# A change to a kernel

A Trainium2 kernel in raw Bass. Each change is traced through the code before it is run; then its result is given, and at the end why.

## The inputs

From the reference program:

~~~python
kernel_name = 'mk_macaron_d2_jaxref_r8_14e3b7'
~~~

The reference program's inputs, by name, type and shape:

~~~text
L0_attn_hidden_states: float32 [4, 512, 128]
L0_attn_attention_mask: float32 [4, 128]
L0_attn_rel_embeddings: float32 [64, 128]
L0_attn_Wq: float32 [128, 128]
L0_attn_bq: float32 [128]
L0_attn_Wk: float32 [128, 128]
L0_attn_bk: float32 [128]
L0_attn_Wv: float32 [128, 128]
L0_attn_bv: float32 [128]
L0_attn_Wo: float32 [128, 128]
L0_attn_bo: float32 [128]
L0_attn_ln_scale: float32 [128]
L0_attn_ln_bias: float32 [128]
L0_ffn_switch_w: float32 [128, 8]
L0_ffn_switch_b: float32 [8]
L0_ffn_w1: float32 [8, 128, 512]
L0_ffn_b1: float32 [8, 512]
L0_ffn_w2: float32 [8, 512, 128]
L0_ffn_b2: float32 [8, 128]
L1_attn_Wk: float32 [128, 128]
L1_attn_bk: float32 [128]
L1_attn_Wq: float32 [128, 128]
L1_attn_bq: float32 [128]
L1_attn_Wv: float32 [128, 128]
L1_attn_bv: float32 [128]
L1_attn_Wp: float32 [128, 128]
L1_attn_bp: float32 [128]
L1_ffn_signatures_raw: float32 [64, 128]
L1_ffn_knot_values: float32 [8]
L1_ffn_temperature: float32 [1]
L1_ffn_compress_w1: float32 [128, 32]
L1_ffn_compress_b1: float32 [32]
L1_ffn_compress_w2: float32 [32, 2]
L1_ffn_compress_b2: float32 [2]
L1_ffn_spline_w1: float32 [64, 2, 16]
L1_ffn_spline_b1: float32 [64, 16]
L1_ffn_spline_w2: float32 [64, 16, 1]
L1_ffn_spline_b2: float32 [64, 1]
L1_ffn_directions: float32 [64, 128]
L1_ffn_norm_gamma: float32 [128]
L1_ffn_norm_beta: float32 [128]
L1_ffn_output_scale: float32 [1]
~~~

## The kernel

This version passes the check below. Parts that the changes do not touch are left out, as marked.

~~~python
from contextlib import ExitStack, contextmanager
import numpy as np
import concourse.bass as bass
from concourse import mybir
F32 = mybir.dt.float32
BF16 = mybir.dt.bfloat16
I32 = mybir.dt.int32
ALU = mybir.AluOpType
ACT = mybir.ActivationFunctionType
AX = mybir.AxisListType
P = 128
B, S, D = 4, 512, 128
STACKS = 2
TILES = B * S // P
# ... lines 15 to 37 left out
KNOTS, GRID, COMP = 8, 16, 32
# ... lines 39 to 41 left out
HEADS, DH = 16, 8
BUCKETS, MAX_REL = 32, 64
NB = S // 64
WIN = 192
GROUP = 4
GROUPS = HEADS // GROUP
T4 = S // P
# ... lines 49 to 63 left out
    runs = []
# ... lines 65 to 71 left out
FAR_POS, NEAR_POS = RIGHT_ROWS[0], LEFT_ROWS[0]
# ... lines 73 to 82 left out
NARROW = 128
RIGHT_ROW = ROW_OF[FAR_POS]
assert LEFT_ROWS[0] == LEFT_ROWS[1] and RIGHT_ROWS[0] == RIGHT_ROWS[1]
TABLE_CHUNKS = 4
CHUNK = TABLE_ROWS // TABLE_CHUNKS
assert CHUNK * TABLE_CHUNKS == TABLE_ROWS and CHUNK % HEADS == 0 and CHUNK <= P
BATCH_CHUNKS = 2 * (TABLE_CHUNKS + 1)
# ... lines 90 to 97 left out
KEY_START = (64, 64, 32, 0)
# ... lines 99 to 108 left out
    for later, first, quads in ((1, 2, [-4, -4, 0, 1, 3, 4]), (2, 0, range(10, 18)), (3, 0, range(24, 32))):
        for place, quad in enumerate(quads):
# ... lines 111 to 127 left out
def attention_dram(nc):
    def dram(n, shape, dt=F32):
# ... lines 130 to 138 left out
def clear_semaphores(nc, sems):
# ... lines 140 to 142 left out
    with nc.Block() as block:
        @block.sync
        def _(sp):
            for first, end in zip(starts, ends):
                sp.sem_clear(range(first, end))
def constants_phase(nc, ctx, x, x_dram, xs_dram, switch):
    def sb(n, shape, dt=F32):
        return ctx.enter_context(nc.sbuf_tensor(f"c_{n}", shape, dt))
# ... lines 151 to 221 left out
    def done(instruction):
        count[0] += 1
        instruction.then_inc(sem, 1)
        engine.wait_ge(sem, count[0])
    return done
def ffn_phase(nc, kept, name, x, arrivals, consts, w, scratch_dram, aside=None, late=None, closing=None, opening=None):
    c = consts
    xs_dram, ys_dram = scratch_dram
    with ExitStack() as ctx:
        own_sems = []
        def sb(n, shape, dt=F32):
            return ctx.enter_context(nc.sbuf_tensor(f"{name}_{n}", shape, dt))
        def ps(n, shape, dt=F32):
            return ctx.enter_context(nc.psum_tensor(f"{name}_{n}", shape, dt))
        def sem(n):
            own_sems.append((opening.ctx if opening else ctx).enter_context(nc.semaphore(f"{name}_{n}")))
            return own_sems[-1]
        def soft_dma_sem(n):
            return kept.enter_context(nc.semaphore(f"{name}_{n}"))
# ... lines 241 to 268 left out
        gate = sb("gate", [P, TILES])
        half_gate = opening.half_gate if opening else sb("half_gate", [P, TILES])
        marks = sb("marks", [P, TILES, EXPERTS])
        first = sb("first", [P, TILES])
# ... lines 273 to 275 left out
        place = sb("place", [P, TILES, EXPERTS])
# ... lines 277 to 284 left out
        before = sb("before", [P, EXPERTS, EXPERTS])
# ... lines 286 to 298 left out
        yg = opening.yg if opening else sb("yg", [P, TILES, D])
# ... lines 300 to 328 left out
        gathered = [sem(f"gathered{b}") for b in range(B)]
# ... lines 330 to 338 left out
        def load_results(queue, first, end):
            for j in range(UNROLL):
                queue.wait_ge(ys_out[j], 16 * len(range(j, ALL_SLOTS, UNROLL)))
            for b in range(first, end):
                queue.dma_start(yg[:, 4 * b:4 * b + 4, :], ys_dram[512 * b:512 * b + 512, :].rearrange("(t p) d -> p t d", p=P))\
                    .then_inc(gathered[b], 16)
        with nc.Block(no_gpsimd_drain=True) as block:
            @block.sync
            def _(sp):
# ... lines 348 to 369 left out
                def load_tokens(s, row):
# ... lines 371 to 378 left out
                    sp.dma_start(xs[:, j, 0:XS_COLS], xs_dram[bass.ds(row_of(row), P), :]).then_inc(xs_in[j], 16)
# ... lines 380 to 443 left out
            def _(act):
# ... lines 445 to 457 left out
                def normalise(g):
                    act.wait_ge(mean_ready, g + 1 if closing else g - 1)
                    for t in range(4 * g, 4 * g + 4):
                        nc.scalar.activation(xn[:, t, 0:D], x[:, t, :], ACT.Identity, bias=newton[:, 6, t:t + 1],
                                             scale=newton[:, 5, t:t + 1]).then_inc(xn_ready, 1)
# ... lines 463 to 509 left out
                for e in range(EXPERTS):
                    end = act.value_load(blank_i[0:1, 0, e:e + 1], min_val=0, max_val=XS_ROWS - P)
                    act.dma_start(xs_dram[bass.ds(end, P), :], c["blank"][:, e, 0:XS_COLS]).then_inc(blanked[e], 16)
# ... lines 513 to 543 left out
            def _(dve):
                done = chain_on(dve, chain)
                def statistics(g):
                    if arrivals:
                        dve.wait_ge(arrivals[0][g], 16)
                    for t in range(4 * g, 4 * g + 4):
                        last = dve.bn_stats(stats[:, t, :], x[:, t, :])
                    done(last)
                    for t in range(4 * g, 4 * g + 4):
                        last = dve.bn_aggr(mv[:, t, :], stats[:, t, :])
                    last.then_inc(var_ready, 1)
# ... lines 555 to 564 left out
                def normalise(g):
                    refine(g)
                    for t in range(4 * g, 4 * g + 4):
                        dve.tensor_scalar(xn[:, t, 0:D], x[:, t, :], mv[:, t, 0:1], newton[:, 5, t:t + 1],
                                          ALU.subtract, ALU.mult).then_inc(xn_ready, 1)
# ... lines 570 to 736 left out
                for b in range(0 if opening else B):
                    dve.wait_ge(gathered[b], 16)
                    for t in range(4 * b, 4 * b + 4):
                        dve.scalar_tensor_tensor(x[:, t, :], yg[:, t, :], half_gate[:, t:t + 1], x[:, t, :], ALU.mult, ALU.add)
            @block.tensor
            def _(pe):
# ... lines 743 to 753 left out
                def count(g):
# ... lines 755 to 757 left out
                    tiles = slice(4 * g, 4 * g + 4)
                    pe.matmul(ps_rank(g)[:, 0:4, :], c["earlier_b"][:, :], onehot_b[:, tiles, :], start=True, stop=False,
                              skip_group_check=True)
                    for k in range(4):
                        last = pe.matmul(ps_rank(g)[:, k + 1:5, :], c["ones_b"][:, :],
                                         onehot_b[:, 4 * g + k:4 * g + k + 1, :].broadcast_to((P, 4 - k, EXPERTS)),
# ... lines 764 to 860 left out
class AttentionWeights:
    LOADS = 8
    BLOCK_STORES = 2 * STACKS + 2
    SCALE = 1.0 / float(np.sqrt(np.float32(DH * 3)))
    def __init__(self, nc, ctx, name, consts, w, dram):
        self.nc, self.name, self.w, self.dram, self.ident = nc, name, w, dram, consts["ident"]
        self.own_sems = []
        def sb(n, shape):
            return ctx.enter_context(nc.sbuf_tensor(f"{name}_{n}", shape, F32))
        def sem(n):
            self.own_sems.append(ctx.enter_context(nc.semaphore(f"{name}_{n}")))
            return self.own_sems[-1]
        self.wext, self.row_bias = sb("wext", [P, 2, EXT]), sb("row_bias", [P, BATCH_CHUNKS])
# ... lines 874 to 880 left out
    def scratch(self):
        with ExitStack() as ctx:
            def sb(n, shape):
                return ctx.enter_context(self.nc.sbuf_tensor(f"{self.name}_{n}", shape, F32))
# ... lines 885 to 898 left out
    def store_blocks(self, sp, n):
        b, side = divmod(n, 2)
        dst = bass.AP(self.dram["stack"][side].tensor, MARGIN + (b * HEADS * 32 + 8) * FAR_PITCH,
                      [(32 * FAR_PITCH, HEADS), (FAR_PITCH, 24), (1, S)])
        src = bass.AP(self.w["block_rows"].tensor, side * 24 * S, [(0, HEADS), (S, 24), (1, S)])
        sp.dma_start(dst, src).then_inc(self.blocks_out, 16)
    def store_edges(self, sp):
        plain = self.w["block_rows"].tensor
        for side in range(2):
            gaps = TABLE_CHUNKS + 1
            sp.dma_start(bass.AP(self.dram["tab"][side].tensor, 0, [(CHUNK_SPAN, gaps), (TAB_SPAN, B), (1, MARGIN)]),
                         bass.AP(plain, 0, [(0, gaps), (0, B), (1, MARGIN)])).then_inc(self.blocks_out, 16)
# ... lines 911 to 928 left out
    def multiply_bias(self, pe):
        pe.wait_ge(self.wext_ready, 2)
        for m in range(BATCH_CHUNKS):
# ... lines 932 to 942 left out
    def shift_positions(self, dve):
        near = self.pos[:, NEAR_POS:NEAR_POS + 1]
        dve.wait_ge(self.pos_scaled, 1)
        dve.tensor_tensor(self.b_far[:, :], self.b_qk[:, :], near.broadcast_to((P, 2)), ALU.add)
        dve.tensor_scalar(self.shifted[:, :], self.pos[:, :], near, self.SCALE, ALU.subtract, ALU.mult).then_inc(self.pos_scaled, 1)
    def spread_positions(self, dve):
        dve.wait_ge(self.pos_scaled, 2)
        for side, rows_ in enumerate((Q_ROWS, K_ROWS)):
            n0 = 0
            while n0 < NP_:
                n = next((n for n in range(n0 + 1, NP_) if rows_[n] != rows_[n - 1] + 1), NP_) - n0
                if side == 0 or rows_[n0:n0 + n] != Q_ROWS[n0:n0 + n]:
                    wide = (P, n, HEADS)
                    last = dve.tensor_tensor(self.pext[:, side, n0 * HEADS:(n0 + n) * HEADS].rearrange("p (r h) -> p r h", h=HEADS),
                                             self.shifted[:, rows_[n0]:rows_[n0] + n].unsqueeze(2).broadcast_to(wide),
                                             self.own_head[:, :].unsqueeze(1).broadcast_to(wide), ALU.mult)
# ... lines 959 to 978 left out
    def copy_bias(self, act):
        act.wait_ge(self.bias_psum, 1)
        self.nc.scalar.copy(self.row_bias[:, :], self.ps[:, 0, 0:BATCH_CHUNKS]).then_inc(self.wext_ready, 1)
def chunk_at(cn):
    order = [side * (TABLE_CHUNKS + 1) + n for n in (*CHUNK_ORDER, TABLE_CHUNKS) for side in range(2)]
    return order[cn % BATCH_CHUNKS]
def chunk_rows(m):
    return CHUNK if m % (TABLE_CHUNKS + 1) < TABLE_CHUNKS else P
def chunk_place(dram, cn):
    b, (side, k) = cn // BATCH_CHUNKS, divmod(chunk_at(cn), TABLE_CHUNKS + 1)
    if k < TABLE_CHUNKS:
        return bass.AP(dram["tab"][side].tensor, row_address(b, k * ROWS_CHUNK), [(S, CHUNK), (1, S)])
    return bass.AP(dram["stack"][side].tensor, MARGIN + b % STACKS * HEADS * 32 * FAR_PITCH,
                   [(32 * FAR_PITCH, HEADS), (FAR_PITCH, DH), (1, S)])
class AttentionOpening:
    ROW_BUFS = 6
    def __init__(self, nc, ctx, kept, name, x, closing, aside, consts, dram):
        self.nc, self.x, self.xn, self.aside, self.c, self.dram = nc, x, closing.xn, aside, consts, dram
        self.ctx, self.own_sems = ctx, []
        def sb(n, shape, dt=F32):
            return ctx.enter_context(nc.sbuf_tensor(f"{name}_{n}", shape, dt))
        def sem(n):
            self.own_sems.append(ctx.enter_context(nc.semaphore(f"{name}_{n}")))
            return self.own_sems[-1]
        self.token_i = sb("token_i", [P, sum(e - a + EXPERTS - 1 for a, e, _ in PARTS_OF[2])], I32)
        self.yg = closing.heads[:, :, :, :].rearrange("p t g k -> p (t g k)").rearrange("p (t d) -> p t d", t=TILES)
        self.half_gate = sb("half_gate", [P, TILES])
# ... lines 1006 to 1010 left out
        self.xn_ready, self.xT_psum, self.xT_ready = sem("xn_ready"), sem("xT_psum"), sem("xT_ready")
        self.tab_psum, self.rows_ready = sem("tab_psum"), sem("rows_ready")
        self.rows_out = [sem(f"rows_out{k}") for k in range(self.ROW_BUFS)]
        self.gathered = [kept.enter_context(nc.semaphore(f"{name}_gathered{b}")) for b in range(B)]
        self.first_rows_in = [sem(f"first_rows_in{k}") for k in range(TABLE_CHUNKS)]
    def gather(self, queue, ys_dram, b):
        queue.dma_start(self.yg[:, T4 * b:T4 * b + T4, :], ys_dram[S * b:S * b + S, :].rearrange("(t p) d -> p t d", p=P))\
            .then_inc(self.gathered[b], 16)
    def add_results(self, dve, b):
        dve.wait_ge(self.gathered[b], 16)
        for t in range(T4 * b, T4 * b + T4):
            last = dve.scalar_tensor_tensor(self.x[:, t, :], self.yg[:, t, :], self.half_gate[:, t:t + 1], self.x[:, t, :],
                                            ALU.mult, ALU.add)
        return last
    def update(self, dve):
        self.done = chain_on(dve, self.chain)
        self.done(self.add_results(dve, 0))
# ... lines 1028 to 1036 left out
    def normalise(self, dve):
        done, newton, mv = self.done, self.newton, self.mv
        dve.wait_ge(self.std_ready, 1)
        done(dve.reciprocal(newton[:, 3, :], newton[:, 0, :]))
        done(dve.scalar_tensor_tensor(newton[:, 1, :], mv[:, :, 1], 1e-5, newton[:, 3, :], ALU.add, ALU.mult))
        done(dve.scalar_tensor_tensor(newton[:, 2, :], newton[:, 1, :], -0.5, newton[:, 3, :], ALU.mult, ALU.mult))
        done(dve.scalar_tensor_tensor(newton[:, 4, :], newton[:, 2, :], 1.5, newton[:, 3, :], ALU.add, ALU.mult))
        for t in range(T4):
            dve.tensor_scalar(self.xn[:, t, :], self.x[:, t, :], mv[:, t, 0:1], newton[:, 4, t:t + 1],
                              ALU.subtract, ALU.mult).then_inc(self.xn_ready, 1)
# ... lines 1047 to 1052 left out
    def copy_turned(self, act):
        act.wait_ge(self.xT_psum, 1)
        self.nc.scalar.copy(self.xnT[:, 0:T4, :].rearrange("p t q -> p (t q)"), self.aside.ps[:, 0, :]).then_inc(self.xT_ready, 1)
    def multiply(self, pe, cn):
        pe.wait_ge(self.xT_ready, 1)
# ... lines 1058 to 1071 left out
    def store_chunk(self, sp, cn):
        sp.wait_ge(self.rows_ready, cn + 1)
        sp.dma_start(chunk_place(self.dram, cn), self.rows[0:chunk_rows(chunk_at(cn)), cn % self.ROW_BUFS, :])\
            .then_inc(self.rows_out[cn % self.ROW_BUFS], 16)
    def load_rows(self, queue, place):
        pair, side = divmod(place, 2)
        k = CHUNK_ORDER[pair]
        queue.wait_ge(self.aside.blocks_out, 16 * self.aside.BLOCK_STORES)
        queue.wait_ge(self.rows_out[place % self.ROW_BUFS], 16 * (place // self.ROW_BUFS + 1))
        what, wide, first = ((self.rows_q, 64, 0), (self.rows_k, NARROW, KEY_START[k] - 64))[side]
        r, t = k * ROWS_CHUNK, what[:, :].tensor
        for half in range(2):
            queue.dma_start(bass.AP(t, half * t.shape[1] + r * wide, [(2 * t.shape[1], P // 2), (wide, ROWS_CHUNK), (1, wide)]),
                            bass.AP(self.dram["tab"][side].tensor, row_address(0, r) + first + half * HEADS // 2 * S,
                                    [(64, P // 2), (HEADS * S, ROWS_CHUNK), (1, wide)])).then_inc(self.first_rows_in[pair], 16)
class ClosingWeights:
    def __init__(self, nc, ctx, name, w):
        def sb(n):
            return ctx.enter_context(nc.sbuf_tensor(f"{name}_{n}", [P, D], F32))
# ... lines 1091 to 1098 left out
def relative_attend(nc, kept, name, x, xn, heads_out, consts, aside, opening, closing, dram, ys_dram):
# ... lines 1100 to 1102 left out
    with ExitStack() as ctx:
        own_sems = []
        def sb(n, shape, dt=F32):
            return ctx.enter_context(nc.sbuf_tensor(f"{name}_{n}", shape, dt))
        def ps(n, shape, dt=F32):
            return ctx.enter_context(nc.psum_tensor(f"{name}_{n}", shape, dt))
        def sem(n):
            own_sems.append(ctx.enter_context(nc.semaphore(f"{name}_{n}")))
            return own_sems[-1]
        GROUPS_ALL = B * GROUPS
        QUADS = GROUPS_ALL * T4
        SLOTS_ = 6
        ROW_BUFS = opening.ROW_BUFS
        EARLY = BATCH_CHUNKS + ROW_BUFS
        LATER = 2 * BATCH_CHUNKS
        LAST = 3 * BATCH_CHUNKS
# ... lines 1119 to 1121 left out
        v = sb("v", [P, TILES, HEADS, DH + 1])
        near = sb("near", [P, 64 * WIN])
# ... lines 1124 to 1133 left out
        ps_row = ps_t[:, 2, :, :].rearrange("p t q -> p (t q)")
        BANK_OF = (0, 1, 2, 0)
        filled, chain = sem("filled"), sem("chain")
# ... lines 1137 to 1146 stand in the diff
        bias_in = [sem(f"bias_in{t}") for t in range(T4)]
        scores_psum, neg_ready, prob_ready, turned_psum = (
            sem("scores_psum"), sem("neg_ready"), sem("prob_ready"), sem("turned_psum"))
# ... lines 1150 to 1152 left out
        def late_quad(cn):
            return cn - EARLY + 1 if cn < LAST else cn - LAST + (15 if cn < LAST + 2 * TABLE_CHUNKS else 16)
        late = {late_quad(cn): cn for cn in range(EARLY, B * BATCH_CHUNKS)}
        def view(what, offset, *dims):
            t = what[:, :].tensor
            return bass.AP(t, offset, [(t.shape[1], P), *dims])
        def half_view(what, half, offset, *dims):
            t = what[:, :].tensor
            return bass.AP(t, half * t.shape[1] + offset, [(2 * t.shape[1], P // 2), *dims])
        def near_build(engine, b, between):
            def arrived(pair):
                if b == 0:
                    engine.wait_ge(opening.first_rows_in[pair], 64)
                else:
                    engine.wait_ge(rows_in[pair], 32 * b)
            arrived(0)
            for a in range(0, 64, 16):
                c0 = a + 64 - RIGHT
                last = engine.tensor_tensor(
                    view(near, a * WIN + c0, (WIN, 16), (1, WIN - c0)), view(rows_q, RIGHT_ROW * 64 + a, (1, 16), (0, WIN - c0)),
                    view(rows_k, RIGHT_ROW * NARROW + c0 - NARROW_AT[RIGHT_ROW], (0, 16), (1, WIN - c0)), ALU.add)
            between(last)
            for pair in range(TABLE_CHUNKS):
                if pair:
                    arrived(pair)
                for d0, d1, pq, _ in RUNS_OF[pair]:
                    at, width, r = 64 - d1, d1 - d0 + 1, ROW_OF[pq]
                    last = engine.tensor_tensor(
                        view(near, at, (WIN + 1, 64), (1, width)), view(rows_q, r * 64, (1, 64), (0, width)),
                        view(rows_k, r * NARROW + at - NARROW_AT[r], (1, 64), (1, width)), ALU.add)
            return last
        with nc.Block() as block:
            @block.sync
            def _(sp):
                def store_chunk(cn):
                    b, (side, k) = cn // BATCH_CHUNKS, divmod(chunk_at(cn), TABLE_CHUNKS + 1)
                    if k == TABLE_CHUNKS and b >= STACKS:
                        last_group = GROUPS * (b - STACKS + 1) - 1
# ... lines 1191 to 1195 left out
                def load_q_rows(b, k, arrived):
                    r = k * ROWS_CHUNK
                    sp.dma_start(view(rows_q, r * 64, (64, ROWS_CHUNK), (1, 64)),
                                 bass.AP(dram["tab"][0].tensor, row_address(b, r),
                                         [(64, P), (HEADS * S, ROWS_CHUNK), (1, 64)])).then_inc(arrived, 16)
                def load_k_rows(b, k, arrived):
                    r = k * ROWS_CHUNK
                    sp.dma_start(view(rows_k, r * NARROW, (NARROW, ROWS_CHUNK), (1, NARROW)),
                                 bass.AP(dram["tab"][1].tensor, row_address(b, r) + KEY_START[k] - 64,
                                         [(64, P), (HEADS * S, ROWS_CHUNK), (1, NARROW)])).then_inc(arrived, 16)
                def wait_chunk(cn):
                    sp.wait_ge(rows_out[cn % ROW_BUFS], 16 * (cn // ROW_BUFS + 1))
                def load_rows(b, place):
# ... lines 1209 to 1218 stand in the diff
                                  [(32 * FAR_PITCH, HEADS), (FAR_PITCH + 64, 6), (1, FAR_LEN)])
                    src = bass.AP(dram["tab"][side].tensor, row_address(b, RIGHT_ROW) + col,
                                  [(S, HEADS), (64, 6), (1, FAR_LEN)])
                    sp.dma_start(dst, src).then_inc(far_out, 16)
                def load_tiles(n):
                    for side, dst in enumerate((qs, ks)):
                        src = bass.AP(dram["stack"][side].tensor, MARGIN + n % (STACKS * GROUPS) * GROUP * 32 * FAR_PITCH, [(FAR_PITCH, P), (1, S)])
                        sp.dma_start(dst[:, n % 2, :], src).then_inc(tiles_in[n % 2], 16)
                def load_bias(n, t):
                    for s in range(2):
                        src = bass.AP(dram["near"].tensor, n * GROUP * (NB * 64 * WIN) + (2 * t + s) * (64 * WIN),
# ... lines 1230 to 1237 left out
                for part in range(2):
                    wait_chunk(part)
                    store_far(0, part)
                closing.load(sp)
                wait_stored(BATCH_CHUNKS)
# ... lines 1243 to 1245 left out
                sp.wait_ge(near_dve, 1)
                store_first_near(0)
                sp.wait_ge(filled, 1)
# ... lines 1249 to 1260 stand in the diff
                        if n >= 2:
                            sp.wait_ge(scores_psum, 16 * (n - 1))
                        if g == 0:
                            sp.wait_ge(far_out, 32 * (b + 1))
                            wait_stored(BATCH_CHUNKS * (b + 1))
                        if n >= 2:
                            load_tiles(n)
# ... lines 1268 to 1275 stand in the diff
                        if n and T4 * (n - 1) + t in late:
                            store_chunk(late[T4 * (n - 1) + t])
                        for later, place in ROW_STEPS.get((n, t), ()):
                            if place == 0 and later > 1:
                                sp.wait_ge(near_pool, later - 1)
                            load_rows(later, place)
                        if g == 1 and t % 2 == 0 and b + 1 < B:
                            wait_chunk((b + 1) * BATCH_CHUNKS + t // 2)
                            store_far(b + 1, t // 2)
            @block.gpsimd
            def _(pool):
                def store_near(b, q0, q1):
                    part = 64 * WIN
                    own = [(part, P), (1, (q1 - q0) * WIN)]
                    pool.dma_start(bass.AP(dram["near"].tensor, b * P * part + q0 * WIN, own),
                                   bass.AP(near[:, :].tensor, q0 * WIN, own)).then_inc(near_out, 16)
                for a in range(0, 64, 16):
# ... lines 1293 to 1298 stand in the diff
                    steps += 1
                    last.then_inc(near_steps, 1)
# ... lines 1301 to 1308 stand in the diff
                        store_near(b, q0, q1)
                        pool.wait_ge(near_out, 16 * (len(LATER_PIECES) * (b - 1) + k + 1))
                full = (P, TILES, D)
# ... lines 1312 to 1314 left out
                pool.tensor_tensor(xn[:, :, :], xn[:, :, :], closing.bo[:, :].unsqueeze(1).broadcast_to(full), ALU.add).then_inc(closing.shifted, 1)
                pool.tensor_tensor(x[:, :, :], x[:, :, :], closing.ln_bias[:, :].unsqueeze(1).broadcast_to(full), ALU.add).then_inc(closing.shifted, 1)
            @block.scalar
            def _(act):
# ... lines 1319 to 1321 left out
                def copy_xT(g):
                    act.wait_ge(xT_psum, g + 1)
                    nc.scalar.copy(xnT[:, 4 * g:4 * g + 4, :], ps_t[:, g % 2, :, :]).then_inc(xT_ready, 1)
# ... lines 1325 to 1334 left out
                for cn in range(BATCH_CHUNKS, BATCH_CHUNKS + 2):
                    copy_rows(cn, ps_s[:, cn % 4, :])
                root(2, 2 * T4, TILES)
                for cn in range(BATCH_CHUNKS + 2, EARLY):
# ... lines 1339 to 1369 left out
            def _(dve):
                done = chain_on(dve, chain)
                def statistics(a, e):
                    for t in range(a, e):
                        last = dve.bn_stats(stats[:, t, :], x[:, t, :])
                    done(last)
                    for t in range(a, e):
                        last = dve.bn_aggr(mv[:, t, :], stats[:, t, :])
                    last.then_inc(var_ready, 1)
                def normalise(n, a, e):
                    dve.wait_ge(std_ready, n)
                    done(dve.reciprocal(rstd[:, a:e], newton[:, 0, a:e]))
                    done(dve.scalar_tensor_tensor(newton[:, 1, a:e], mv[:, a:e, 1], 1e-5, rstd[:, a:e], ALU.add, ALU.mult))
                    done(dve.scalar_tensor_tensor(newton[:, 2, a:e], newton[:, 1, a:e], -0.5, rstd[:, a:e], ALU.mult, ALU.mult))
                    done(dve.scalar_tensor_tensor(newton[:, 4, a:e], newton[:, 2, a:e], 1.5, rstd[:, a:e], ALU.add, ALU.mult))
                    for t in range(a, e):
                        dve.tensor_scalar(xn[:, t, :], x[:, t, :], mv[:, t, 0:1], newton[:, 4, t:t + 1],
                                          ALU.subtract, ALU.mult).then_inc(xn_ready, 1)
# ... lines 1388 to 1408 stand in the diff
                def add_terms(u):
                    n, t, j = u // 16, u // GROUP % T4, u % GROUP
                    k = u % SLOTS_
# ... lines 1412 to 1420 left out
                def close_heads(q):
# ... lines 1422 to 1424 left out
                    dve.reciprocal(rate[:, :], by_head[:, :, DH]).then_inc(rates_ready, 1)
                    dve.wait_ge(rates_ready, q + 1)
                    dve.tensor_tensor(heads_out[:, t, n, :].rearrange("p (j d) -> p j d", j=GROUP), by_head[:, :, 0:DH],
                                      rate[:, :].unsqueeze(2).broadcast_to((P, GROUP, DH)), ALU.mult).then_inc(heads_ready, 1)
                for q in range(QUADS + 4):
# ... lines 1430 to 1434 left out
                        add_terms(4 * q + 1)
                    if 3 <= q < QUADS + 3:
                        close_heads(q - 3)
# ... lines 1438 to 1443 stand in the diff
                    for k in range(4):
                        t = 4 * g + k
                        pe.wait_ge(xn_ready, t + 1)
                        if g == 3 and k == 0:
                            pe.wait_ge(xT_ready, 2)
                        last = pe.transpose(ps_t[:, g % 2, k, :], xn[:, t, :], ident[:, :])
                    last.then_inc(xT_psum, 1)
                def row_products(cn, bank):
                    b, m = cn // BATCH_CHUNKS, chunk_at(cn)
                    side, k = divmod(m, TABLE_CHUNKS + 1)
                    n = chunk_rows(m)
                    pe.matmul(bank[0:n, :], wext[:, side, k * CHUNK:k * CHUNK + n],
                              xnT[:, T4 * b:T4 * b + T4, :].rearrange("p t q -> p (t q)"), start=True, stop=True).then_inc(tab_psum, 1)
                def early(cn):
# ... lines 1458 to 1478 stand in the diff
                        pe.wait_ge(tiles_in[n % 2], 32 * (n // 2) + 32)
                    if q:
                        pe.wait_ge(neg_ready, 4 * q)
                    for j in range(GROUP):
                        r = slice(32 * j, 32 * j + 32)
# ... lines 1484 to 1497 left out
                def weigh(q):
                    n, t = divmod(q, T4)
                    b, g = divmod(n, GROUPS)
# ... lines 1501 to 1505 left out
                    for i in range(T4):
                        for j in range(GROUP):
                            last = pe.matmul(ps_c[32 * j:32 * j + DH + 1, :], v[:, T4 * b + i, GROUP * g + j, :],
                                             probT[:, q % 2, j, i, :], start=(i == 0), stop=(i == T4 - 1), tile_position=(0, 32 * j))
                    last.then_inc(weighed, 1)
                def turn_heads(q):
                    pe.wait_ge(headT_ready, q + 1)
                    pe.transpose(ps_g, headT[:, :], ident[:, :]).then_inc(heads_turned, 1)
# ... lines 1514 to 1519 stand in the diff
                        row_products(late[q], ps_row)
                    if 3 <= q:
                        turn_heads(q - 3)
# ... lines 1523 to 1528 left out
class AttentionClosing:
    def __init__(self, nc, ctx, name, x, consts, w):
        self.nc, self.name, self.x, self.c = nc, name, x, consts
        self.xn = ctx.enter_context(nc.sbuf_tensor(f"{name}_xn", [P, TILES, D], F32))
        self.heads = ctx.enter_context(nc.sbuf_tensor(f"{name}_heads", [P, T4, B * GROUPS, GROUP * DH], F32))
# ... lines 1534 to 1548 left out
    def tiles(self, b):
        return slice(T4 * b, T4 * b + T4)
    def turn(self, pe, b):
# ... lines 1552 to 1555 left out
        for t in range(T4):
            last = pe.transpose(self.psT[:, b % 2, t, :],
                                self.heads[:, t, b * GROUPS:(b + 1) * GROUPS, :].rearrange("p g k -> p (g k)"), self.c["ident"][:, :])
# ... lines 1559 to 1581 left out
        self.done = chain_on(dve, self.chain)
        dve.wait_ge(self.weights.shifted, 2)
    def combine(self, dve, b):
        done, ts = self.done, self.tiles(b)
        dve.wait_ge(self.y_psum, b + 1)
        add = dve.tensor_tensor(self.y[:, ts, :], self.y_banks[b % 2], self.xn[:, ts, :], ALU.add).then_inc(self.y_read, 1)
# ... lines 1588 to 1595 left out
        done, ts, newton, mv = self.done, self.tiles(b), self.newton, self.mv
# ... lines 1597 to 1602 left out
    def close(self, dve, b):
        done, ts, full = self.done, self.tiles(b), (P, T4, D)
        dve.wait_ge(self.scaled_ready, T4 * b + T4)
        done(dve.tensor_tensor(self.gained[:, ts, :], self.scaled[:, ts, :], self.weights.ln_scale[:, :].unsqueeze(1).broadcast_to(full), ALU.mult))
        done(dve.tensor_tensor(self.x[:, ts, :], self.gained[:, ts, :], self.x[:, ts, :], ALU.add))
class LayerOneWeights:
    def __init__(self, nc, ctx, name, consts, spline, causal):
        self.nc, self.ident, self.segment_ids = nc, consts["ident"], consts["segment_ids"]
        self.own_sems = []
        def sb(n, shape):
            return ctx.enter_context(nc.sbuf_tensor(f"{name}_{n}", shape, F32))
        def sem(n):
            self.own_sems.append(ctx.enter_context(nc.semaphore(f"{name}_{n}")))
            return self.own_sems[-1]
# ... lines 1617 to 1677 left out
    def shape(self, dve):
        done = chain_on(dve, self.chain)
# ... lines 1680 to 1689 left out
        for g in range(4):
            part = slice(COMP * g, COMP * g + COMP)
            dve.tensor_copy(self.cw2[part, g, :], self.cw2_in[part, :])
# ... lines 1693 to 1715 left out
class SplineOpening:
    HALF = TILES // 2
    def __init__(self, nc, ctx, kept, name, x, consts):
        self.nc, self.x, self.c = nc, x, consts
        def sb(n, shape):
            return ctx.enter_context(nc.sbuf_tensor(f"{name}_{n}", shape, F32))
        def sem(n):
            return kept.enter_context(nc.semaphore(f"{name}_{n}"))
# ... lines 1724 to 1727 left out
        self.done = None
# ... lines 1729 to 1731 left out
        def done(instruction):
            self.counted[0] += 1
            instruction.then_inc(self.chain, 1)
            dve.wait_ge(self.chain, self.counted[0])
        self.done = done
    def half_of(self, h):
        return slice(self.HALF * h, self.HALF * h + self.HALF)
    def statistics(self, dve, g):
        tiles = range(4 * g, 4 * g + 4)
        for t in tiles:
            last = dve.bn_stats(self.stats[:, t, :], self.x[:, t, :])
        self.done(last)
        for t in tiles:
            last = dve.bn_aggr(self.mv[:, t, :], self.stats[:, t, :])
        last.then_inc(self.var_ready, 1)
# ... lines 1747 to 1753 left out
        ts, newton, mv, done = self.half_of(h), self.newton, self.mv, self.done
# ... lines 1755 to 1773 left out
def spline_phase(nc, kept, name, x, consts, lw, opening, opened, out=None):
    c = consts
    HALF = TILES // 2
    N = HALF * 8
    with ExitStack() as ctx:
        def sb(n, shape, dt=F32):
            return ctx.enter_context(nc.sbuf_tensor(f"{name}_{n}", shape, dt))
        def sem(n):
            return kept.enter_context(nc.semaphore(f"{name}_{n}"))
# ... lines 1783 to 1790 left out
        best, marks, ranked, first = sb("best", [P, HALF]), sb("marks", [P, HALF, 8]), sb("ranked", [P, HALF, 8]), sb("first", [P, HALF])
# ... lines 1792 to 1817 left out
        def half_of(h):
            return slice(HALF * h, HALF * h + HALF)
        with nc.Block() as block:
# ... lines 1821 to 1829 left out
            def _(pool):
                for g in range(4):
                    if g == 3:
                        pool.wait_ge(opening.mean_ready, 2)
                    ts = slice(4 * g, 4 * g + 4)
                    pool.tensor_tensor(x_shifted[:, ts, :], x[:, ts, :], lw.beta[:, :].unsqueeze(1).broadcast_to((P, 4, D)), ALU.add)\
# ... lines 1836 to 1894 left out
            def _(dve):
                done = chain_on(dve, chain)
                flat, grid = (P, N), (P, HALF, GRID)
                def statistics(tiles, of, table, moments):
                    for t in tiles:
                        last = dve.bn_stats(table[:, t, :], of[:, t, :])
                    done(last)
                    for t in tiles:
                        last = dve.bn_aggr(moments[:, t, :], table[:, t, :])
                    return last
# ... lines 1905 to 1937 left out
                def mark_tiles(h):
                    four = (P, HALF, CLUSTERS, PER)
                    dve.tensor_tensor(tile_hot[:, half_of(h), :].rearrange("p t (c j) -> p t c j", c=CLUSTERS),
                                      chosen[:, 0, half_of(h), :].unsqueeze(3).broadcast_to(four),
                                      chosen[:, 1, half_of(h), :].unsqueeze(2).broadcast_to(four), ALU.mult).then_inc(hot_ready, 1)
                def magnitude(h):
                    ts = half_of(h)
                    def part(a, n):
# ... lines 1946 to 1954 left out
                def move_along(h):
# ... lines 1956 to 1959 left out
                    statistics(range(HALF * h, HALF * h + HALF), y, stats2, mv2).then_inc(var2_ready, 1)
# ... lines 1961 to 2082 left out
def causal_phase(nc, kept, name, x, consts, lw, opening):
    c = consts
    T = S // P
    with ExitStack() as ctx:
        def sb(n, shape, dt=F32):
            return ctx.enter_context(nc.sbuf_tensor(f"{name}_{n}", shape, dt))
        def ps(n, shape, dt=F32):
            return ctx.enter_context(nc.psum_tensor(f"{name}_{n}", shape, dt))
        def sem(n):
            return kept.enter_context(nc.semaphore(f"{name}_{n}"))
# ... lines 2093 to 2106 left out
        xn_by_dve, xn_by_act, xT_psum, xT_ready = sem("xn_by_dve"), sem("xn_by_act"), sem("xT_psum"), sem("xT_ready")
        kq_psum, kq_ready, v_psum, v_ready = sem("kq_psum"), sem("kq_ready"), sem("v_psum"), sem("v_ready")
# ... lines 2109 to 2114 left out
        with nc.Block() as block:
            @block.scalar
            def _(act):
# ... lines 2118 to 2122 left out
                def normalise(b):
                    act.wait_ge(mean_ready, b + 1)
                    for t in range(T * b, T * b + T):
                        nc.scalar.activation(xn[:, t, :], x[:, t, :], ACT.Identity, bias=newton[:, 6, t:t + 1],
                                             scale=newton[:, 5, t:t + 1]).then_inc(xn_by_act, 1)
                def copy_xT(b):
                    act.wait_ge(xT_psum, b + 1)
                    nc.scalar.copy(xnT[:, batch(b), :].rearrange("p t q -> p (t q)"), ps_turn[:, :]).then_inc(xT_ready, 1)
# ... lines 2131 to 2178 left out
            def _(dve):
                done = chain_on(dve, chain)
                def statistics(b):
                    for t in range(T * b, T * b + T):
                        last = dve.bn_stats(stats[:, t, :], x[:, t, :])
                    done(last)
                    for t in range(T * b, T * b + T):
                        last = dve.bn_aggr(mv[:, t, :], stats[:, t, :])
                    last.then_inc(var_ready, 1)
# ... lines 2188 to 2202 left out
                def bias_values(b):
# ... lines 2204 to 2206 left out
                    dve.tensor_tensor(v[:, b % 2, :, :], ps_turn[:, :].rearrange("p (t d) -> p t d", t=T),
                                      lw.b_v[:, :].unsqueeze(1).broadcast_to((P, T, D)), ALU.add).then_inc(v_ready, 1)
# ... lines 2209 to 2258 left out
            def _(pe):
                def turn(b):
                    if b:
                        pe.wait_ge(v_ready, b)
# ... lines 2263 to 2266 left out
                def keys_and_queries(b, n):
                    pe.wait_ge(xT_ready, b + 1)
# ... lines 2269 to 2274 left out
                def values(b):
                    pe.wait_ge(xT_ready, b + 1)
                    for t in range(T):
                        last = pe.matmul(ps_turn[:, t * D:(t + 1) * D], xnT[:, T * b + t, :], lw.w_v[:, :], start=True, stop=True)
                    last.then_inc(v_psum, 1)
# ... lines 2280 to 2286 left out
                def gather(b):
                    pe.wait_ge(v_ready, b + 1)
# ... lines 2289 to 2319 left out
def network(nc, inputs, out, tables):
# ... lines 2321 to 2325 left out
    with ExitStack() as ctx:
        x = ctx.enter_context(nc.sbuf_tensor("x_tokens", [P, TILES, D], F32))
        c, arrivals = constants_phase(nc, ctx, x, inputs["L0_attn_hidden_states"], sorted_tokens, weights("L0_ffn_"))
        attention_w, dram = weights("L0_attn_", "own_head", "block_rows"), attention_dram(nc)
# ... lines 2330 to 2339 left out
        with ExitStack() as spline_ctx:
            first = SplineOpening(nc, spline_ctx, ctx, "l1f0", x, c)
# ... lines 2342 to 2360 left out
~~~

## The check

Each version is built for the chip and then run in the instruction-level simulator with its race detector on. The run must end, and the outputs must be finite and agree with the reference within bounds. A version can fail by a data race, a semaphore race, a deadlock, NaN or inf, wrong values, a read of memory that it has not written, or a refusal by the build. The simulator fills memory that was never written with NaN and refuses most reads of bytes that still belong to an earlier tile. The race detector takes semaphore waits and drains, with what follows from them, as order. Queue order serves between TensorE's matmuls and transposes, except in the row-tile case below; on another engine it does not order a compute instruction's write after an earlier compute instruction's read, whatever the distance. It also counts as data races, when nothing orders them, two engines on one PSUM bank and 32-partition quadrant, reads included; two matmuls from different row tiles of one tiling mode into one bank and quadrant; and two Pool instructions in which different Q7 cores both read or both write the same 16 partitions, the cores being counted from each operand's start partition. A wait on an engine's compute instruction covers its earlier compute instructions. Most reads of SBUF or PSUM bytes last written under another tensor's name are refused, padding included.

## Change 1, to the kernel above

~~~diff
--- before.py
+++ after.py
@@ -1137,10 +1137,11 @@
         var_ready, std_ready = sem("var_ready"), sem("std_ready")
         xn_ready, xT_psum, xT_ready = opening.xn_ready, opening.xT_psum, opening.xT_ready
         v_psum, v_ready = sem("v_psum"), sem("v_ready")
+        results_added = sem("results_added")
         tab_psum, rows_ready, rows_out = opening.tab_psum, opening.rows_ready, opening.rows_out
         rows_in, far_out = [sem(f"rows_in{k}") for k in range(TABLE_CHUNKS)], sem("far_out")
         near_out = kept.enter_context(nc.semaphore(f"{name}_near_out"))
-        first_near_out = [sem(f"first_near_out{half}") for half in range(2)]
+        first_near_out = [sem(f"first_near_out{part}") for part in range(3)]
         near_cleared = sem("near_cleared")
         near_steps, near_dve, near_pool = sem("near_steps"), sem("near_dve"), sem("near_pool")
         tiles_in = [sem(f"tiles_in{k}") for k in range(2)]
@@ -1209,10 +1210,11 @@
                     pair, side = divmod(place, 2)
                     wait_chunk(b * BATCH_CHUNKS + place)
                     (load_q_rows, load_k_rows)[side](b, CHUNK_ORDER[pair], rows_in[pair])
-                def store_first_near(half):
+                def store_first_near(place):
                     part = 64 * WIN
-                    sp.dma_start(bass.AP(dram["near"].tensor, half * (P // 2) * part, [(part, P // 2), (1, part)]),
-                                 half_view(near, half, 0, (1, part))).then_inc(first_near_out[half], 16)
+                    half, first, n = ((0, 0, P // 4), (0, P // 4, P // 4), (1, 0, P // 2))[place]
+                    sp.dma_start(bass.AP(dram["near"].tensor, (half * (P // 2) + first) * part, [(part, n), (1, part)]),
+                                 bass.AP(near[:, :].tensor, (2 * first + half) * part, [(2 * part, n), (1, part)])).then_inc(first_near_out[place], 16)
                 def store_far(b, part):
                     side, first, col = ((0, 8, 64 - FAR_LEN), (1, 14, 128))[part]
                     dst = bass.AP(dram["stack"][side].tensor, MARGIN + (b % STACKS * HEADS * 32 + first) * FAR_PITCH + col,
@@ -1249,12 +1251,13 @@
                 sp.wait_ge(first_near_out[0], 16)
                 for t in range(T4):
                     load_bias(0, t)
+                store_first_near(1)
                 for cn in range(BATCH_CHUNKS, EARLY):
                     store_chunk(cn)
                 load_rows(1, 0)
                 load_rows(1, 1)
                 sp.wait_ge(bias_in[T4 - 1], 32)
-                store_first_near(1)
+                store_first_near(2)
                 for n in range(GROUPS_ALL):
                     b, g = divmod(n, GROUPS)
                     if n:
@@ -1268,8 +1271,8 @@
                     for t in range(T4):
                         if n:
                             sp.wait_ge(neg_ready, 16 * (n - 1) + 4 * (t + 1))
-                            if n == GROUPS // 2 and t == 0:
-                                sp.wait_ge(first_near_out[1], 16)
+                            if n in (1, GROUPS // 2) and t == 0:
+                                sp.wait_ge(first_near_out[n], 16)
                             elif g == 0 and t == 0:
                                 sp.wait_ge(near_out, 16 * len(LATER_PIECES) * b)
                             load_bias(n, t)
@@ -1293,6 +1296,8 @@
                     last = pool.memset(view(near, a * WIN, (WIN, 16), (1, a + 16 + 64 - LEFT)), 0.0)
                 last.then_inc(near_cleared, 1)
                 pool.memset(bias[:, :, :], 0.0).then_inc(filled, 1)
+                for b in range(1, B):
+                    opening.add_results(pool, b).then_inc(results_added, 1)
                 steps = 0
                 def between(last):
                     nonlocal steps
@@ -1301,8 +1306,8 @@
                     pool.wait_ge(near_steps, steps)
                 for b in range(1, B):
                     if b == 1:
-                        for half in range(2):
-                            pool.wait_ge(first_near_out[half], 16)
+                        for part in range(3):
+                            pool.wait_ge(first_near_out[part], 16)
                     near_build(pool, b, between).then_inc(near_pool, 1)
                     pool.wait_ge(near_pool, b)
                     for k, (q0, q1) in enumerate(LATER_PIECES):
@@ -1388,21 +1393,22 @@
                 def between(last):
                     done(last)
                     dve.wait_ge(near_cleared, 1)
-                near_build(dve, 0, between).then_inc(near_dve, 1)
-                done(opening.add_results(dve, 1))
-                statistics(T4, 2 * T4)
-                normalise(1, T4, 2 * T4)
-                opening.add_results(dve, 2)
-                done(opening.add_results(dve, 3))
-                statistics(2 * T4, TILES)
-                normalise(2, 2 * T4, TILES)
-                done(dve.memset(v[:, :, :, DH:], 1.0))
-                for b in range(B):
+                def keep_values(b):
                     dve.wait_ge(v_psum, b + 1)
                     dve.tensor_tensor(v[:, T4 * b:T4 * b + T4, :, 0:DH],
                                       (ps_cg[:, :], ps_row)[b % 2].rearrange("p (t h d) -> p t h d", t=T4, h=HEADS),
                                       bv[:, :].rearrange("p (h d) -> p h d", h=HEADS).unsqueeze(1).broadcast_to((P, T4, HEADS, DH)),
                                       ALU.add).then_inc(v_ready, 1)
+                done(dve.memset(v[:, :, :, DH:], 1.0))
+                near_build(dve, 0, between).then_inc(near_dve, 1)
+                dve.wait_ge(results_added, 1)
+                statistics(T4, 2 * T4)
+                keep_values(0)
+                normalise(1, T4, 2 * T4)
+                dve.wait_ge(results_added, B - 1)
+                statistics(2 * T4, TILES)
+                keep_values(1)
+                normalise(2, 2 * T4, TILES)
                 def copy_turned(u):
                     dve.wait_ge(turned_psum, u + 1)
                     dve.tensor_copy(probT[:, u // GROUP % 2, u % GROUP, :, :], ps_t[:, BANK_OF[u % GROUP], :, :]).then_inc(copied_dve, 1)
@@ -1438,6 +1444,9 @@
                     if q < QUADS:
                         add_terms(4 * q + 2)
                         add_terms(4 * q + 3)
+                    if q == 0:
+                        keep_values(2)
+                        keep_values(3)
             @block.tensor
             def _(pe):
                 def turn_tokens(g):
@@ -1458,21 +1467,19 @@
                     if cn >= BATCH_CHUNKS + 4:
                         pe.wait_ge(rows_ready, cn - 3)
                     row_products(cn, ps_s[:, cn % 4, :])
-                turn_tokens(1)
-                pe.wait_ge(xT_ready, 2)
-                for cn in range(BATCH_CHUNKS, EARLY):
-                    early(cn)
-                turn_tokens(2)
-                turn_tokens(3)
-                pe.wait_ge(xT_ready, 4)
-                for b in range(B):
+                def values(b):
+                    pe.wait_ge(xT_ready, b + 1)
                     if b >= 2:
                         pe.wait_ge(v_ready, b - 1)
                     for t in range(T4):
                         last = pe.matmul((ps_cg[:, :], ps_row)[b % 2][:, t * P:t * P + P], xnT[:, T4 * b + t, :], wv[:, :], start=True, stop=True)
                     last.then_inc(v_psum, 1)
+                values(0)
+                turn_tokens(1)
+                values(1)
+                for cn in range(BATCH_CHUNKS, EARLY):
+                    early(cn)
                 pe.wait_ge(rows_ready, EARLY)
-                pe.wait_ge(v_ready, B)
                 def score(q):
                     n, t = divmod(q, T4)
                     if t == 0:
@@ -1514,6 +1521,13 @@
                 for q in range(QUADS + 3):
                     if q < QUADS:
                         score(q)
+                    if q == 0:
+                        turn_tokens(2)
+                        turn_tokens(3)
+                        values(2)
+                        values(3)
+                    if q == 1:
+                        pe.wait_ge(v_ready, B)
                     if q in late:
                         if q >= 2:
                             pe.wait_ge(copied_dve, 2 * (q - 2) + 1)
~~~

### Trace

1. The hunks in order.
- 1137: new semaphore `results_added`; `first_near_out` grows from 2 to 3.
- 1209: `store_first_near` takes three pieces of `near`.
- 1249: SP issues piece 1 after the group 0 bias loads, and piece 2 later.
- 1268: SP waits for piece n at n = 1 and n = 2.
- 1293: Pool runs `add_results` for b = 1..3, touching `x`, `yg`, `half_gate`.
- 1301: Pool waits for three pieces before rewriting `near`.
- 1388: on DVE the `v` memset moves first, the adds leave, and `keep_values(0)`, `keep_values(1)` interleave with the statistics.
- 1438: `keep_values(2)`, `keep_values(3)` move to the end of DVE trip 0.
- 1458: PE runs `values(0)`, `turn_tokens(1)`, `values(1)`, then the early chunks.
- 1514: PE does turns 2, 3 and values 2, 3 after `score(0)`, and waits `v_ready` 4 at q = 1.

2. Are the three pieces the same bytes as the two halves? One row is `part` = 64·192 elements, also the row length of `near`. The old half 0 took SBUF partitions 0, 2, ..., 126 to DRAM rows 0..63. Place 0 has (0, 0, 32): partitions 0..62 even, rows 0..31. Place 1 has (0, 32, 32): the offset is `2 * first + half` = 64 rows, so partitions 64..126 even, rows 32..63. Place 2 has (1, 0, 64): partitions 1..127 odd, rows 64..127. The union is exact and nothing leaves the tensor. The partition step stays in dim 0, which the Trainium skill's DMA page requires of SBUF patterns.

3. Does each bias load have its rows? `load_bias` starts at `n * GROUP * (NB * 64 * WIN)`, 32 rows per n. Group 0 reads rows 0..31, after `sp.wait_ge(first_near_out[0], 16)`. Group 1 reads rows 32..63, and the test `n in (1, GROUPS // 2)` gives a wait on piece 1. Group 2 reads 64..95 behind piece 2; group 3 reads 96..127, after the same SP wait. From n = 4 the `elif` on `near_out` is unchanged. Each piece semaphore gets 16 from one DMA.

4. Can Pool overwrite `near` while a piece is still being read? Pool's b = 1 trip waits for `first_near_out[part]`, part 0..2, before `near_build`. Piece 2 is issued by SP after `bias_in[T4 - 1]` reaches 32 and behind the early chunk stores; Pool feeds that path by `near_cleared`, `filled` and `results_added` (up to 3). All three are incremented before Pool's wait for the pieces, and the adds wait only for `gathered`, which SP issues earlier, so no cycle arises.

5. Pool's adds. `scalar_tensor_tensor` takes `yg` and `x` tiles in SBUF, with `half_gate[:, t:t + 1]`, a [P, 1] scalar; no operand is in PSUM, the memory Pool cannot reach. The Trainium skill does not say outright whether this opcode is offered on Pool, which leaves some doubt. All operands start at partition 0, so each core stays in its own 16 partitions. The bytes of `yg` are under the `closing.heads` name and arrive by `gather`; `add_results` waits `gathered[b]` 16 on whichever engine it gets. `half_gate` comes from the earlier phase, across its Block boundary.

6. Who reads `x` after Pool? DVE waits `results_added` 1 before statistics of tiles 4..7, and `B - 1` = 3 before tiles 8..15. The increments come only from Pool, one per batch on the last of four instructions, and a wait covers earlier ones. Tiles of b = 2 written during the first statistics are not read there.

7. Could `heads` be written while Pool still reads `yg`, its alias? `close_heads` first runs at q = 3 on DVE, whose stream has passed the wait for 3. That orders it. Pool's later `x` plus `ln_bias` rereads `x` it wrote; its guarding waits are on left-out lines 1312 to 1314. The neighbouring `xn` add must follow PE's reads of `xn`, a chain through DVE back to `results_added`, but that wait is not printed.

8. DVE's first part. `done(dve.memset(v[:, :, :, DH:], 1.0))` counts in the same chain and waits for itself; columns 0:DH come from `keep_values`, disjoint. `near_build` waits `first_rows_in` and `near_cleared`, both independent of PE's new order. `statistics(T4, 2 * T4)` then signals ACT, and `keep_values(0)` needs `v_psum` 1.

9. PE's first part. `values(0)` waits `xT_ready` 1, given by `copy_turned` in the opening, and writes `ps_cg`. It depends on no DVE work of this block, so DVE's wait is met. `wv` and `bv` are loaded on lines left out; the old PE and DVE printed paths had no wait of their own for them either, so their arrival cannot be settled from the page. `turn_tokens(1)` waits `xn_ready` 5..8 from `normalise(1)`, and writes `ps_t` bank 1. `values(1)` waits `xT_ready` 2 and writes `ps_row`, `ps_t` bank 2.

10. Does a cycle close at `keep_values(1)`? DVE first runs `statistics(2 * T4, TILES)`, then waits `v_psum` 2. PE reaches that after ACT's `copy_xT(1)`, which needs turn 1, fed by `normalise(1)`, already done. ACT then copies chunks 10 and 11 and runs `root(2, ...)`, whose variance DVE has already signalled. PE's early 12 and 13 wait for nothing; 14 waits `rows_ready` 11 and 15 waits 12, met by those copies. `normalise(2)` thus gets `std_ready` 2. No cycle.

11. Trip 0. PE waits `rows_ready` 16, so all four `ps_s` banks are read, then `score(0)` writes them; `if q:` skips `neg_ready`. Then turn 2 writes `ps_t` bank 0, which no printed access in this block used before. Turn 3 rewrites bank 1 after `pe.wait_ge(xT_ready, 2)`. `values(2)` waits `xT_ready` 3 and `v_ready` 1, protecting `ps_cg`; `values(3)` waits 4 and 2, protecting `ps_row`. ACT's `copy_xT(2)` and `(3)` sit in left-out lines, in the passing code after `root(2, ...)`. DVE's `add_terms(0..3)` need `score(0)`, already issued ahead of the turns. Then `keep_values(2)` and `(3)` find `v_psum` 3 and 4.

12. Trip 1. `score(1)` waits `neg_ready` 4, incremented before `keep_values(2)`. Then `pe.wait_ge(v_ready, B)` holds PE until `ps_row` has been read for b = 3. The first late chunk is `late_quad(16)` = 1, and `row_products(late[1], ps_row)` stands below that wait. The q = 2 form, `copied_dve` 2·(q − 2) + 1 = 1, is unchanged and implies that quad 0 is turned in trip 1, hence also below the wait. Thus `ps_t` banks 0 and 1 are free too, since `values(3)` waited `xT_ready` 4. The last trips are untouched.

13. Was anything lost with the removed `pe.wait_ge(v_ready, B)` before the loop? `weigh` reads `v` and writes `ps_c`; no weights exist before quad 0 is turned in trip 1, below the new wait. DVE reading `ps_s` in trip 0 meets PE's moved turns and values only in `ps_t` and `ps_cg`, other tensors.

14. Every traced wait is met and every reused bank is guarded. What remains open is Pool's acceptance of the opcode and the left-out waits around `wv`, `x` and `copy_xT`. The riskiest new access is Pool's in-place write of `x` tiles 4..15 against DVE's `bn_stats`; `dve.wait_ge(results_added, 1)` and `dve.wait_ge(results_added, B - 1)` close it. The forecast is a pass, with a build refusal or a data race as the lesser chances.

Verdict before the run: it passes the check (chance of passing: 80 in 100).

### Result

The version was refused by the build.

~~~text
ValueError: I-5938: Engine Pool is invalid for TensorScalarPtr instruction. Must be DVE. A scalar_tensor_tensor runs only on the Vector engine (DVE), and the compiler refuses the program. Use nc.vector.scalar_tensor_tensor
  line 2350, in network: relative_attend(nc, ctx, "l0am", x, closing.xn, closing.heads, c, aside, opening, closing.weights, dram, token_results)
  line 1288, in relative_attend: @block.gpsimd
  line 1300, in _: opening.add_results(pool, b).then_inc(results_added, 1)
  line 1022, in add_results: last = dve.scalar_tensor_tensor(self.x[:, t, :], self.yg[:, t, :], self.half_gate[:, t:t + 1], self.x[:, t, :],
~~~

## Trying a fix

The message refuses a TensorScalarPtr instruction on engine Pool: a `scalar_tensor_tensor` runs only on the Vector engine. The added line `opening.add_results(pool, b).then_inc(results_added, 1)` hands Pool to a helper written for DVE, whose body issues `dve.scalar_tensor_tensor`. The build stops at its first call, b = 1; all twelve calls for b = 1..3 have the fault. Step 5 only left the opcode in doubt. A repair that keeps the adds on Pool needs an opcode used there, and must still form `yg * half_gate + x`. Two `tensor_tensor` instructions per batch do so: a product in place in `yg`, then the sum into `x`. The sum reads what the product wrote, so a wait is needed between them; Pool's `between` supplies it. Batch 0 stays on DVE through the helper.

~~~diff
--- before.py
+++ after.py
@@ -1297,6 +1297,4 @@
                 last.then_inc(near_cleared, 1)
                 pool.memset(bias[:, :, :], 0.0).then_inc(filled, 1)
-                for b in range(1, B):
-                    opening.add_results(pool, b).then_inc(results_added, 1)
                 steps = 0
                 def between(last):
@@ -1305,4 +1303,10 @@
                     last.then_inc(near_steps, 1)
                     pool.wait_ge(near_steps, steps)
+                for b in range(1, B):
+                    ts = slice(T4 * b, T4 * b + T4)
+                    pool.wait_ge(opening.gathered[b], 16)
+                    between(pool.tensor_tensor(opening.yg[:, ts, :], opening.yg[:, ts, :],
+                                               opening.half_gate[:, ts].unsqueeze(2).broadcast_to((P, T4, D)), ALU.mult))
+                    pool.tensor_tensor(x[:, ts, :], opening.yg[:, ts, :], x[:, ts, :], ALU.add).then_inc(results_added, 1)
                 for b in range(1, B):
                     if b == 1:
~~~

Pool already runs `tensor_tensor` with a broadcast operand, so the refusal should go. `results_added` still rises once per batch, after the sum, and DVE's waits for 1 and 3 keep their meaning. `near_steps` rises three times earlier, matched by `steps`. The new write of `yg` precedes DVE's writes of `heads` through the wait for 3. A race or deadlock hidden by the refusal, resting on left-out waits, is the main risk. Chance of passing: 80 in 100.

The patched version passed the check.

The run confirms that the build accepts the two `tensor_tensor` forms on Pool and that the wait from `between` orders them; the patched version was not run on a chip. It cures the fault for the check and keeps the adds on Pool. It gives up the fused instruction and overwrites `yg` with the product. The wait on `near_steps` is order that the sum needs. No other printed place gives Pool this opcode.

## Why change 1 failed

The build's message supplies the deciding rule: this opcode is accepted only on the Vector engine. A helper that calls its instructions on its engine parameter issues them on whichever engine object it receives; the parameter name `dve` restricts nothing. Before the change, every printed call of `add_results` passed a DVE engine object, so the same body was valid.

On a chip. The build refuses this version, so no program exists and nothing reaches a chip.

The trace in hindsight. Step 5 stood on the exact line. It noted that the opcode's place on Pool "leaves some doubt", then checked partitions, bytes and semaphores and moved on; step 14 left "Pool's acceptance of the opcode" open and still forecast a pass at 80 in 100. The open question was weighed as a small risk when it decided the build. Step 14 also named Pool's in-place write of `x` as the riskiest new access, but the fault was the opcode of the instruction that makes that write. The printed code gave a hint: each printed `scalar_tensor_tensor` is issued through `dve`, while the printed Pool compute consists of `memset` and `tensor_tensor`, including `near_build(pool, b, between)`, which calls `engine.tensor_tensor`. The diff was the first to give `add_results` another engine. The order found in steps 6 and 7, by the waits on `results_added`, holds and carries over to the patched version, where it also orders Pool's new write of `yg` before DVE's writes of `heads`.

To carry over. When a change passes a different engine to a shared helper, check each instruction in the helper against what that engine accepts; a `scalar_tensor_tensor` moved from DVE to Pool is refused by the build, while `tensor_tensor` with a broadcast operand is taken for the add and mult on SBUF operands used here.
